# A change to a kernel

A Trainium2 kernel in raw Bass. Each change is traced through the code before it is run; then its result is given, and at the end why.

## The inputs

From the reference program:

~~~python
kernel_name = 'mk_pixart_resid_d2_seqx_r8_f3f431'
~~~

The reference program's inputs, by name, type and shape:

~~~text
x: float32 [4, 512, 128]
cond_1024: float32 [4, 128]
ctx_1024: float32 [4, 77, 128]
mask_BxS_bf0: bool [4, 512]
mask_BxS2_bf0: bool [4, 77]
L0_xcond_q_mu: float32 [1, 1, 128]
L0_xcond_q_logsig: float32 [1, 1, 128]
L0_xcond_lnkv_g: float32 [128]
L0_xcond_lnkv_b: float32 [128]
L0_xcond_lnq_g: float32 [128]
L0_xcond_lnq_b: float32 [128]
L0_xcond_lnm_g: float32 [128]
L0_xcond_lnm_b: float32 [128]
L0_xcond_lnp_g: float32 [128]
L0_xcond_lnp_b: float32 [128]
L0_xcond_wk: float32 [128, 128]
L0_xcond_bk: float32 [128]
L0_xcond_wv: float32 [128, 128]
L0_xcond_bv: float32 [128]
L0_xcond_wq: float32 [128, 128]
L0_xcond_bq: float32 [128]
L0_xcond_wu: float32 [128, 128]
L0_xcond_bu: float32 [128]
L0_xcond_w1: float32 [128, 128]
L0_xcond_b1: float32 [128]
L0_xcond_w2: float32 [128, 128]
L0_xcond_b2: float32 [128]
L0_ffn_w_g: float32 [128, 8]
L0_ffn_c_fc: float32 [8, 128, 512]
L0_ffn_c_proj: float32 [8, 512, 128]
L1_xcond_n1_w: float32 [6, 256, 128]
L1_xcond_n1_b: float32 [6, 256]
L1_xcond_n2_w: float32 [6, 256, 128]
L1_xcond_n2_b: float32 [6, 256]
L1_xcond_n3_w: float32 [6, 256, 128]
L1_xcond_n3_b: float32 [6, 256]
L1_xcond_qkv_w: float32 [6, 384, 128]
L1_xcond_so_w: float32 [6, 128, 128]
L1_xcond_cq_w: float32 [6, 128, 128]
L1_xcond_ck_w: float32 [6, 128, 128]
L1_xcond_cv_w: float32 [6, 128, 128]
L1_xcond_co_w: float32 [6, 128, 128]
L1_xcond_f1_w: float32 [6, 512, 128]
L1_xcond_f1_b: float32 [6, 512]
L1_xcond_f2_w: float32 [6, 128, 512]
L1_xcond_f2_b: float32 [6, 128]
L1_ffn_ln1_w: float32 [128]
L1_ffn_ln1_b: float32 [128]
L1_ffn_w1: float32 [512, 128]
L1_ffn_b1: float32 [512]
L1_ffn_ln2_w: float32 [512]
L1_ffn_ln2_b: float32 [512]
L1_ffn_w2: float32 [128, 512]
L1_ffn_b2: float32 [128]
~~~

## The kernel

This version passes the check below. Parts that the changes do not touch are left out, as marked.

~~~python
from contextlib import ExitStack, contextmanager
import numpy as np
import concourse.bass as bass
from concourse import mybir
ALU = mybir.AluOpType
ACT = mybir.ActivationFunctionType
AX = mybir.AxisListType
F32 = mybir.dt.float32
BF16 = mybir.dt.bfloat16
I32 = mybir.dt.int32
U8 = mybir.dt.uint8
P = 128
B, S, D = 4, 512, 128
TB = S // P
T = B * TB
N_CTX = 77
NC_ALL = B * N_CTX
SLOT_STEPS = 3
EXPERTS, HID, TOP_K = 8, 512, 2
AT_ONCE = 4
# ... lines 21 to 23 left out
LAYERS, HEADS, HD = 6, 16, 8
PAIRS = HEADS // 2
GROUPS = HEADS // 4
UNITS = B * GROUPS
# ... lines 28 to 34 left out
PRODUCTS = 6
ROWS_HEAD = HD * PRODUCTS
ROW_MASK = 2 * ROWS_HEAD
ROW_SHIFT = ROW_MASK + 1
ROWS_MAX = ROW_SHIFT
ROWS_ALL = ROW_SHIFT + 6
# ... lines 41 to 59 left out
def row_moments(dve, chain, rows, tiles, st, first=0):
# ... lines 61 to 67 left out
def root_seed(dve, chain, n, tiles, st, first=0):
# ... lines 69 to 72 left out
def root_step(dve, chain, n, tiles, st, first=0):
# ... lines 74 to 81 left out
    for _ in range(ROOT_STEPS):
        chain.link(root_step(dve, chain, n, tiles, st))
def normalise_batch(dve, chain, out, rows, b, st):
    first = b * TB
    row_moments(dve, chain, rows, TB, st, first)
    root_seed(dve, chain, P, TB, st, first)
    for _ in range(ROOT_STEPS):
# ... lines 89 to 97 left out
def stage(nc):
    with ExitStack() as ctx:
# ... lines 100 to 105 left out
        for i, number in enumerate(numbers):
            if i == 0 or numbers[i - 1] != number - 1:
                first = number
            if i + 1 == len(numbers) or numbers[i + 1] != number + 1:
                nc.gpsimd.sem_clear(range(first, number + 1))
        nc.all_engine_barrier()
def load_and_prepare(nc, a, m, sem):
    x_in, ctx_in, mats, rows_in, consts = sem("x_in"), sem("ctx_in"), sem("mats_in"), sem("rows_in"), sem("consts_in")
    ident, ident0, lnx, lnc, ctx_ps, ctx_sb, kv_ps, kv_sb = (sem(n) for n in (
# ... lines 115 to 118 left out
    with nc.Block() as block:
        @block.sync
        def _(sp):
            sp.dma_start(m.x[:], a["x"].rearrange("b (t p) d -> p (b t) d", p=P)).then_inc(x_in, 16)
            sp.dma_start(m.ctx[0:N_CTX], a["ctx"].rearrange("b n d -> n b d")).then_inc(ctx_in, 16)
# ... lines 124 to 138 left out
            for i in range(2):
                sp.dma_start(m.k6[ROW_SHIFT:ROWS_ALL, i], m.shift_rows[:]).then_inc(shift_out, 16)
            for b in range(B):
                sp.dma_start(m.kc6[ROW_SHIFT:ROWS_ALL, b, :, 0:N_CTX], m.shift_rows[:, :, 0:N_CTX]).then_inc(shift_out, 16)
                sp.dma_start(m.kc6[ROW_MASK:ROW_MASK + 1, b, :, 0:N_CTX],
                             a["neg_cmask"][b:b + 1, :].unsqueeze(1).to_broadcast([1, HEADS, N_CTX])).then_inc(shift_out, 16)
# ... lines 145 to 147 left out
        def _(pool):
            chain = Chain(pool, pch)
            pool.memset(m.ident[:], 0.0).then_inc(ident0, 1)
            pool.wait_ge(ident0, 1)
            pool.affine_select(out=m.ident[:], in_=m.ident[:], compare_op=ALU.not_equal, fill=1.0, base=0,
                               pattern=[[-1, P]], channel_multiplier=1).then_inc(ident, 1)
            pool.wait_ge(ident, 1)
            pool.tensor_copy(m.ident_bf[:], m.ident[:]).then_inc(ident, 1)
# ... lines 156 to 169 left out
            pool.memset(m.kc6[:].rearrange("p b h n -> p (b h n)").bitcast(F32), 0.0).then_inc(stack0, 1)
# ... lines 171 to 178 left out
        def _(act):
# ... lines 180 to 192 left out
            nc.scalar.copy(m.slot_v[0:N_CTX, :, 0:D], m.ps[0:N_CTX, 4, :].rearrange("n (b d) -> n b d", b=B)).then_inc(kv_sb, 1)
        @block.tensor
        def _(pe):
            pe.wait_ge(ident, 2)
# ... lines 197 to 235 left out
def slot_step(nc, a, m, sem):
# ... lines 237 to 240 left out
    with nc.Block() as block:
# ... lines 242 to 246 left out
        def _(pe):
# ... lines 248 to 254 left out
            def queries(b):
# ... lines 256 to 284 left out
        def _(act):
            for k in range(B + 2):
# ... lines 287 to 295 left out
                if b >= 0:
                    act.wait_ge(mx, b + 1)
                    nc.scalar.activation(m.attn[0:N_CTX, b, :], m.ps[0:N_CTX, 4 + b % 2, :], ACT.Exp, bias=m.negmx[0:N_CTX, b:b + 1],
                                         scale=scale, accum_out=m.psum_rows[0:N_CTX, b:b + 1]).then_inc(probs, 1)
        @block.vector
        def _(dve):
# ... lines 302 to 307 left out
            for b in range(B):
                dve.wait_ge(logits, b + 1)
                chain.link(nc.vector.reduce_max(m.rowmx[0:N_CTX, b:b + 1], m.ps[0:N_CTX, 4 + b % 2, :], AX.X))
                nc.vector.tensor_scalar(m.negmx[0:N_CTX, b:b + 1], m.rowmx[0:N_CTX, b:b + 1], -scale, None, ALU.mult).then_inc(mx, 1)
# ... lines 312 to 393 left out
def route_tokens(nc, a, m, sem):
    (dch, hat, turned, xt, logit, first, second, counted, wg_in, gate) = [sem(n) for n in (
# ... lines 396 to 398 left out
    with nc.Block() as block:
# ... lines 400 to 429 left out
        def _(dve):
# ... lines 431 to 441 left out
            for k, chosen in enumerate((first, second)):
                chain.link(nc.vector.tensor_reduce(top[:, k, :], rest[:], AX.X, ALU.max))
                chain.link(nc.vector.tensor_tensor(pick[:], rest[:], top[:, k, :].unsqueeze(2).to_broadcast(by_e), ALU.is_equal))
                chain.link(nc.vector.tensor_tensor(pick[:], pick[:], m.prefer[:].unsqueeze(1).to_broadcast(by_e), ALU.mult))
                chain.link(nc.vector.tensor_reduce(m.best[:], pick[:], AX.X, ALU.max))
                chain.link(nc.vector.tensor_tensor(m.onehot[:, k], pick[:], m.best[:].unsqueeze(2).to_broadcast(by_e), ALU.is_equal))
# ... lines 448 to 457 left out
            nc.vector.tensor_tensor(m.gate[:], m.gate[:], m.best[:].unsqueeze(2).to_broadcast(by_e), ALU.subtract).then_inc(gate, 1)
# ... lines 459 to 461 left out
            chain.link(nc.vector.tensor_tensor(m.gate[:], m.gate[:], m.best[:].unsqueeze(2).to_broadcast(by_e), ALU.mult))
            dve.wait_ge(counted, 2)
            for k in range(TOP_K):
# ... lines 465 to 468 left out
                else:
                    chain.link(nc.vector.tensor_copy(run[:, 0:1, :], m.total[:].unsqueeze(1)))
                for t in range(1, T):
                    chain.link(nc.vector.tensor_tensor(run[:, t, :], run[:, t - 1, :], tot[:, t - 1, :], ALU.add))
                chain.link(nc.vector.tensor_tensor(m.total[:], run[:, T - 1, :], tot[:, T - 1, :], ALU.add))
# ... lines 474 to 479 left out
def some_experts(nc, a, m, sem, turn):
    (h_ps, h_sb, o_ps, o_sb, share) = [sem(n) for n in ("ex_h_ready", "ex_h", "ex_out_ready", "ex_added", "ex_share")]
    w_in = [sem(f"ex_weights{u}") for u in range(AT_ONCE)]
    steps = [(u, b) for u in range(AT_ONCE) for b in range(B)]
    with nc.Block() as block:
# ... lines 485 to 492 left out
        def _(pe):
            def up(i):
                u, b = steps[i]
# ... lines 496 to 502 left out
            def down(i):
                u, b = steps[i]
# ... lines 505 to 512 left out
            for i in range(len(steps) + 1):
                if i < len(steps):
# ... lines 515 to 518 left out
        def _(act):
            for i in range(len(steps)):
# ... lines 521 to 526 left out
        def _(dve):
            nc.vector.tensor_copy(m.share2[:], m.share[:, bass.ts(turn, AT_ONCE), :]).then_inc(share, 1)
            dve.wait_ge(share, 1)
            for i, (u, b) in enumerate(steps):
# ... lines 531 to 557 left out
def store_query_parts(sp, dst, parts, stored):
    sp.dma_start(dst[:, 0:3, :], parts[:, 0:3, :]).then_inc(stored, 16)
    sp.dma_start(dst[:, 3:5, :], parts[:, 0:2, :]).then_inc(stored, 16)
    sp.dma_start(dst[:, 5:6, :], parts[:, 0:1, :]).then_inc(stored, 16)
def store_key_parts(sp, dst, parts, stored):
    n = parts.shape[2]
    sp.dma_start(dst[:, 0:3, :], parts[:, 0:1, :].to_broadcast([P, 3, n])).then_inc(stored, 16)
    sp.dma_start(dst[:, 3:5, :], parts[:, 1:2, :].to_broadcast([P, 2, n])).then_inc(stored, 16)
    sp.dma_start(dst[:, 5:6, :], parts[:, 2:3, :]).then_inc(stored, 16)
def attend(nc, a, m, sem, layer):
    (w_in, w_rest, p_ada_ps, p_ada, p_dch, p_turned, p_xn, p_q_ps, p_read, p_rot, p_hi, p_low, p_mid, p_lo, p_v_ps, p_v_sb) = [
        sem(f"sp_{n}") for n in ("weights", "weights_rest", "ada_ready", "ada", "dve", "turned", "xn", "qk_ready", "qk_read",
                                     "rotated", "high", "less_high", "middle", "low", "v_ready", "v")]
    p_out = [sem(f"sp_stored{i}") for i in range(4)]
    p_norm = COLS["n1"][0]
    p_rounds = [(w, w + "r", b) for b in range(B) for w in "qk"]
    (kq0, kq1, s_ready, s_read, maxima, mt_ps, mt_sb, m_rows, st_ready, probs, pv, sums_ready, inverted, widened, u_sb, spread, on,
# ... lines 575 to 577 left out
    (x_ada_ps, x_ada, x_v_ps, x_v, x_stats, x_hat, x_turned, x_xn, x_ps, x_read, x_rot, x_hi, x_low, x_mid, x_lo, x_stored, x_stacked, pch,
# ... lines 579 to 581 left out
        "moments")]
    kq, kq_first = (kq0, kq1), sem("sa_stacked_first")
    turn_bank, product_banks = 4, ((0, 1), (2, 6))
    x_rows, (x_q, x_swap, x_left) = m.hat[:, 0:TB, :], [m.hat[:, i * TB:(i + 1) * TB, :].rearrange("p t d -> p (t d)") for i in (1, 2, 3)]
    x_parts = m.xnT[:, 1:B, :].rearrange("p b n -> p (b n)").bitcast(BF16).rearrange("p (c n) -> p c n", n=S)[:, 0:3]
    last_round = B
    t_rows = m.big[:, 4 * S:5 * S].rearrange("p (t d) -> p t d", t=TB)
    t_q, t_swapped, t_left = (m.big[:, lo * S:(lo + 1) * S] for lo in (5, 6, 7))
    t_xn = m.big[:, 8 * S:9 * S]
    t_parts = m.big[:, 9 * S:9 * S + 3 * S // 2].bitcast(BF16).rearrange("p (c n) -> p c n", c=3)
    def x_width(r):
        return S if r else NC_ALL
    def of_context(r, *views):
        return [v[:, 0:x_width(r)] if r else v[:, 0:NC_ALL].rearrange("p (b n) -> p b n", b=B) for v in views]
    def table(r, v):
        return v[:] if r else v[:, 0:N_CTX].unsqueeze(1).to_broadcast([P, B, N_CTX])
    wo = w_of(m, "so")
    scale = float(np.float32(1.0) / np.float32(np.sqrt(HD)))
    st_bank, s_bank, pv_bank, aux = 0, 3, 6, 7
    steps = 4 * TB
    total = UNITS * steps
    ahead = 28
    turn_at, gather_at, spread_at, project_at = 6, 9, 12, 14
# ... lines 605 to 611 stand in the diff
        "weighted", "sums", "sums_inverted", "inverse_widened", "unit_copied", "inverse_spread", "unit_done", "projected", "added", "dve",
        "stacked2", "mask_row")]
    c_kq = (c_kq0, c_kq1, c_kq2)
    c_q6 = (m.q6[:, 0], m.q6[:, 1], m.q6_third)
    c_wo = w_of(m, "co")
# ... lines 617 to 643 stand in the diff
    with nc.Block() as block:
        @block.sync
        def _(sp):
            sp.dma_start(m.w[:, 0:W_FIRST], a["w"][layer][:, 0:W_FIRST]).then_inc(w_in, 16)
            sp.dma_start(m.cols[:], a["cols"][layer]).then_inc(w_in, 16)
            sp.dma_start(m.w[:, W_FIRST:W_COLS], a["w"][layer][:, W_FIRST:W_COLS]).then_inc(w_rest, 16)
            sp.dma_start(m.f2b[:], a["f2_b"][layer].partition_broadcast(P)).then_inc(w_rest, 16)
            def load(b):
                for i in (2 * b, 2 * b + 1):
                    sp.wait_ge(p_out[i % 4], 48 * (i // 4 + 1))
                if b >= 2:
                    sp.wait_ge(st_ready, (b - 1) * GROUPS * steps)
                if b == 0:
                    load_pairs(b, 0, 2, kq_first)
                load_pairs(b, 0 if b else 2, PAIRS, kq[b % 2])
            def load_pairs(b, i0, i1, loaded):
                src = a["queries"][b].rearrange("(i r) c n -> (r c) i n", i=PAIRS)
                sp.dma_start(m.q6[0:ROW_MASK, b % 2, i0:i1], src[:, i0:i1]).then_inc(loaded, 16)
                src = a["keys"][b].rearrange("(i u r) c n -> u (r c) i n", u=2, r=HD)
                for u in range(2):
                    dst = m.k6[u * ROWS_HEAD:(u + 1) * ROWS_HEAD, b % 2].rearrange("r (i u) n -> r u i n", u=2)[:, u]
                    sp.dma_start(dst[:, i0:i1], src[u][:, i0:i1]).then_inc(loaded, 16)
                sp.dma_start(m.k6[ROW_MASK:ROW_MASK + 1, b % 2, 2 * i0:2 * i1],
                             a["neg_mask"][b:b + 1, :].unsqueeze(1).to_broadcast([1, 2 * (i1 - i0), S])).then_inc(loaded, 16)
            def store(r):
                if r < last_round:
                    sp.wait_ge(x_lo, r + 1)
                else:
                    sp.wait_ge(t_lo, 1)
                if r == 0:
# ... lines 674 to 701 stand in the diff
                    sp.wait_ge(st_ready, (B - 1 + b) * GROUPS * steps)
                elif b == 2:
                    sp.wait_ge(o_ps, B)
                else:
                    sp.wait_ge(c_st_ready, (b - 2) * c_steps)
                sp.dma_start(c_q6[b % 3][0:ROW_MASK], a["queries"][b].rearrange("(i r) c n -> (r c) i n", i=PAIRS)).then_inc(c_kq[b % 3], 16)
            def c_shift(b):
                sp.wait_ge(c_mt_sb, b + 1)
# ... lines 710 to 719 stand in the diff
            c_load(3)
            c_shift(2)
            c_shift(3)
        @block.tensor
        def _(pe):
            def max_scores(at):
                n, qt, h = at // steps, at % steps // 4, at % 4
# ... lines 727 to 729 left out
                elif at == steps or (at % (GROUPS * steps) == 0):
# ... lines 731 to 733 left out
                nc.tensor.matmul(m.ps[:, s_bank + at % 3, :], m.q6[0:ROWS_MAX, b % 2, 2 * g + h // 2, qt * P:(qt + 1) * P],
# ... lines 735 to 740 left out
            def turn_maxima(n):
                pe.wait_ge(maxima, n + 1)
                take_aux(mt_sb, n + 1)
# ... lines 744 to 747 left out
            def shifted_scores(at):
                n, kt, j = at // steps, at % steps // 4, at % 4
                b, g = n // GROUPS, n % GROUPS
                if at % steps == 0:
                    pe.wait_ge(m_rows, 16 * (n + 1))
                if at >= 3:
                    pe.wait_ge(probs, at - 2)
                nc.tensor.matmul(m.ps[:, st_bank + at % 3, :], m.k6[:, b % 2, 4 * g + j, kt * P:(kt + 1) * P],
                                 m.q6[:, b % 2, 2 * g + j // 2, :], start=True, stop=True).then_inc(st_ready, 1)
            def weigh_values(quad):
                n, kt = quad // TB, quad % TB
                b, g = n // GROUPS, n % GROUPS
                pe.wait_ge(probs, 4 * (quad + 1))
                if kt == 0 and n >= 1:
                    pe.wait_ge(u_sb, n)
                for j in range(4):
                    last = nc.tensor.matmul(m.ps[32 * j:32 * j + 32, pv_bank, :], m.vaug[:, b, kt, 4 * g + j, :], m.probs[:, quad % 2, j, :],
                                            start=(kt == 0), stop=(kt == TB - 1))
                last.then_inc(pv, 1)
            def gather_sums(n):
                pe.wait_ge(u_sb, n + 1)
                take_aux(inverted, n + 1)
                for t in range(TB):
                    last = nc.tensor.transpose(m.ps[:, aux, t * P:(t + 1) * P], m.unit[:, n % 2, t * P:(t + 1) * P], m.ident[:])
                last.then_inc(sums_ready, 1)
            def spread_inverse(n):
                pe.wait_ge(widened, n + 1)
                take_aux(on, n + 1)
                for t in range(TB):
                    last = nc.tensor.transpose(m.ps[:, aux, t * P:(t + 1) * P], m.inverse[:, n % 2, t, :, :].rearrange("p h r -> p (h r)"),
                                               m.ident[:])
# ... lines 779 to 788 left out
            def context_values():
                take_aux(x_v, 1)
                for b in range(B):
                    last = nc.tensor.matmul(m.ps[0:N_CTX, aux, b * D:(b + 1) * D], m.ctxT[:, b * N_CTX:(b + 1) * N_CTX], w_of(m, "cv"),
# ... lines 793 to 800 left out
            def turn_state(r):
                if r < last_round:
# ... lines 803 to 806 left out
                rows = x_rows if r < last_round else t_rows
                for t in range(TB):
                    last = nc.tensor.transpose(m.ps[:, aux, t * P:(t + 1) * P], rows[:, t, :], m.ident[:])
                last.then_inc(x_turned, 1)
            def product(r, half):
# ... lines 812 to 815 left out
                rhs = m.ctxT[:] if r == 0 else m.xnT[:, 0, :] if r < last_round else t_xn
# ... lines 817 to 822 left out
            def c_max_scores(at):
                b, qt, g = at // c_steps, at % c_steps // GROUPS, at % GROUPS
                if at % c_steps == 0:
                    pe.wait_ge(c_kq[b % 3], 16 * (b // 3 + 1))
                if at == 2 * c_steps:
                    pe.wait_ge(c_row_ones, 2)
                if at >= 2:
                    pe.wait_ge(c_s_read, at - 1)
                for h in range(4):
                    last = nc.tensor.matmul(m.ps[:, c_s_bank + at % 2, h * N_CTX:(h + 1) * N_CTX],
                                            c_q6[b % 3][0:ROWS_MAX, 2 * g + h // 2, qt * P:(qt + 1) * P],
                                            m.kc6[0:ROWS_MAX, b, 4 * g + h, 0:N_CTX], start=True, stop=True)
                last.then_inc(c_s_ready, 1)
# ... lines 836 to 842 left out
            def c_shifted_scores(at):
                b, h = at // c_steps, at % c_steps
# ... lines 845 to 848 left out
                nc.tensor.matmul(m.ps[:, c_st_bank + at % 3, :], m.kc6[:, b, h, :], c_q6[b % 3][:, h // 2, :],
                                 start=True, stop=True).then_inc(c_st_ready, 1)
            def c_weigh_values(quad):
                b, g = quad // GROUPS, quad % GROUPS
                pe.wait_ge(c_probs, 4 * (quad + 1))
                if quad >= 1:
                    pe.wait_ge(c_u_sb, quad)
                for j in range(4):
                    last = nc.tensor.matmul(m.ps[32 * j:32 * j + 32, c_pv_bank, :], m.vcaug[:, b, 4 * g + j, :],
                                            m.cprobs[quad % 2][:, j, :], start=True, stop=True)
                last.then_inc(c_pv, 1)
            def c_gather_sums(quad):
                pe.wait_ge(c_u_sb, quad + 1)
                c_take_aux(c_inverted, quad + 1)
                for t in range(TB):
                    last = nc.tensor.transpose(m.ps[:, aux0, t * P:(t + 1) * P],
                                               m.units[:, quad // GROUPS % 2, quad % GROUPS, t * P:(t + 1) * P], m.ident[:])
                last.then_inc(c_sums_ready, 1)
            def c_spread_inverse(quad):
                pe.wait_ge(c_widened, quad + 1)
                take_aux(c_on, quad + 1)
                for t in range(TB):
                    last = nc.tensor.transpose(m.ps[:, aux1, t * P:(t + 1) * P],
                                               m.inverses[:, quad % GROUPS, 4 * t:4 * t + 4, :].rearrange("p h r -> p (h r)"), m.ident[:])
                last.then_inc(c_spread, 1)
            def c_project_out(b):
                pe.wait_ge(c_on, GROUPS * (b + 1))
                c_take_aux(c_added, b + 1)
                for t in range(TB):
                    for g in range(GROUPS):
                        last = nc.tensor.matmul(m.ps[:, aux0, t * P:(t + 1) * P], m.units[:, b % 2, g, t * P:(t + 1) * P],
                                                c_wo[:, g * D:(g + 1) * D], start=(g == 0), stop=(g == GROUPS - 1))
# ... lines 881 to 886 left out
            for b in range(B):
# ... lines 888 to 891 left out
                for t in range(TB):
                    last = nc.tensor.transpose(m.ps[:, turn_bank + b % 2, t * P:(t + 1) * P], m.hat[:, b * TB + t, :], m.ident[:])
                last.then_inc(p_turned, 1)
            for i, (name, swapped, b) in enumerate(p_rounds):
# ... lines 896 to 909 left out
            for at in range(ahead):
                max_scores(at)
                if at == steps + 2:
                    pe.wait_ge(p_v_sb, B)
                    turn_maxima(0)
            pe.wait_ge(p_read, len(p_rounds))
            pe.wait_ge(w_rest, 32)
            for at in range(total + steps + 2):
                n, s = at // steps, at % steps
# ... lines 919 to 927 stand in the diff
                if s % 4 == 3 and 0 <= at // 4 - 1 < total // 4:
                    weigh_values(at // 4 - 1)
                if s == turn_at and n + 1 < UNITS:
                    turn_maxima(n + 1)
                if s == gather_at and n >= 1:
                    gather_sums(n - 1)
                if s == spread_at and n >= 1:
                    spread_inverse(n - 1)
                if project_at <= at % (GROUPS * steps) < project_at + TB and at > GROUPS * steps:
                    project_out(n // GROUPS - 1, at % (GROUPS * steps) - project_at)
# ... lines 938 to 941 left out
                if s == turn_state_last and n % 4 == 2 and 2 < n < UNITS:
                    turn_state(n // 4)
                if s in products_at and n % 4 == 3 and n < UNITS:
                    half = products_at.index(s)
                    take_aux(x_read, 2 * (n // 4) + half + 1)
# ... lines 947 to 952 stand in the diff
            for at in range(len(c_early), c_total + c_steps):
                b, s = at // c_steps, at % c_steps
                if at < c_total:
                    c_shifted_scores(at)
                for due in c_max_due(at):
                    c_max_scores(due)
# ... lines 959 to 966 left out
                if at == turn_state_at:
                    turn_state(last_round)
                if at in product_at:
                    half = product_at.index(at)
                    take_aux(t_swap, half + 1)
                    product(last_round, half)
                if at >= c_project_at and (at - c_project_at) % c_steps == 0:
                    c_project_out((at - c_project_at) // c_steps)
        @block.scalar
        def _(act):
            def copy_maxima(n):
                act.wait_ge(mt_ps, n + 1)
                if n >= 2:
                    act.wait_ge(m_rows, 16 * (n - 1))
                nc.scalar.copy(m.mt[0:12, n % 2, :], m.ps[0:12, aux, :].bitcast(BF16)[:, 0:S]).then_inc(mt_sb, 1)
# ... lines 982 to 986 left out
            def scale_shift(r):
# ... lines 988 to 992 left out
                nc.scalar.activation(m.xnT[:, 0, :] if r < last_round else t_xn, m.ps[:, aux, :], ACT.Identity, bias=m.ada[:, B + b:B + b + 1],
# ... lines 994 to 1000 left out
            def first_part(r, rotated, count):
                act.wait_ge(rotated, count)
                if r >= 1:
                    act.wait_ge(x_stored, 48 * r)
                n = x_width(r)
                parts, whole = (x_parts, x_q) if r < last_round else (t_parts, t_q)
                nc.scalar.copy(parts[:, 0, 0:n], whole[:, 0:n]).then_inc(x_hi, 1)
            def second_part(r, less_high, count):
                act.wait_ge(less_high, count)
                n = x_width(r)
                parts, left = (x_parts, x_left) if r < last_round else (t_parts, t_left)
                nc.scalar.copy(parts[:, 1, 0:n], left[:, 0:n]).then_inc(x_mid, 1)
# ... lines 1013 to 1017 left out
            def c_copy_unit(quad):
                b, g = quad // GROUPS, quad % GROUPS
                act.wait_ge(c_pv, quad + 1)
# ... lines 1021 to 1023 left out
            def p_first_part(i):
                act.wait_ge(p_rot, i + 1)
                if i >= 4:
                    act.wait_ge(p_out[i % 4], 48 * (i // 4))
                nc.scalar.copy(m.parts[:, i % 4, 0], m.rot[:, i % 2]).then_inc(p_hi, 1)
            def p_second_part(i):
                act.wait_ge(p_low, i + 1)
                nc.scalar.copy(m.parts[:, i % 4, 1], m.left[:, i % 2]).then_inc(p_mid, 1)
# ... lines 1032 to 1036 left out
            for i in range(len(p_rounds) + 1):
                if i < len(p_rounds):
                    p_first_part(i)
                if i < len(p_rounds) and p_rounds[i][0] == "k":
                    b = p_rounds[i][2]
                    act.wait_ge(p_v_ps, b + 1)
                    nc.scalar.copy(m.vaug[:, b, :, :, 0:HD], m.ps[:, aux, :].rearrange("p (t h d) -> p t h d", t=TB, d=HD)).then_inc(p_v_sb, 1)
# ... lines 1044 to 1046 left out
            act.wait_ge(p_lo, len(p_rounds))
            for at in range(total):
                n, s = at // steps, at % steps
# ... lines 1050 to 1059 left out
                if s == turn_at + 1 and n + 1 < UNITS:
                    copy_maxima(n + 1)
                if s == values_at + 2 and n == 1:
                    act.wait_ge(x_v_ps, 1)
                    nc.scalar.copy(m.vcaug[0:N_CTX, :, :, 0:HD],
                                   m.ps[0:N_CTX, aux, :].rearrange("n (b h d) -> n b h d", b=B, d=HD)).then_inc(x_v, 1)
                if s == part_at[0] and n % 4 == 3:
                    first_part(n // 4, x_rot, n // 4 + 1)
                if s == part_at[1] and n % 4 == 3:
                    second_part(n // 4, x_low, n // 4 + 1)
                if at == c_turn_first + 1:
                    act.wait_ge(m_rows, 16 * UNITS)
                    c_copy_maxima(0)
            copy_unit(UNITS - 1)
            act.wait_ge(x_stored, 48 * last_round)
            for at in range(c_total):
                b, s = at // c_steps, at % c_steps
# ... lines 1077 to 1081 left out
                if at == turn_state_at:
                    scale_shift(last_round)
                if at == product_at[1] + 2:
                    first_part(last_round, t_rot, 1)
                if at == product_at[1] + 5:
                    second_part(last_round, t_low, 1)
# ... lines 1088 to 1093 left out
            for quad in range((c_total - 1 - c_copy_at) // 4 + 1, c_total // 4):
                c_copy_unit(quad)
        @block.gpsimd
        def _(pool):
# ... lines 1098 to 1123 left out
            def widen(n):
                pool.wait_ge(inverted, n + 1)
                if n >= 2:
                    pool.wait_ge(spread, n - 1)
                nc.gpsimd.tensor_copy(m.inverse[:, n % 2].rearrange("p t h r -> p (t h) r"),
                                      m.invsum[:, 0].rearrange("p t h -> p (t h)").unsqueeze(2).to_broadcast([P, 4 * TB, 32])).then_inc(widened, 1)
            def p_less_first(i):
                pool.wait_ge(p_hi, i + 1)
                if i >= 2:
                    pool.wait_ge(p_lo, i - 1)
                nc.gpsimd.tensor_tensor(m.left[:, i % 2], m.rot[:, i % 2], m.parts[:, i % 4, 0],
                                        ALU.subtract).then_inc(p_low, 1)
            def p_third_part(i):
                pool.wait_ge(p_mid, i + 1)
                nc.gpsimd.tensor_tensor(m.parts[:, i % 4, 2], m.left[:, i % 2], m.parts[:, i % 4, 1],
                                        ALU.subtract).then_inc(p_lo, 1)
            for i in range(len(p_rounds) + 1):
                if i < len(p_rounds):
                    p_less_first(i)
                if i >= 1:
                    p_third_part(i - 1)
# ... lines 1145 to 1154 stand in the diff
            pool.wait_ge(o_ps, B)
            pool.wait_ge(x_lo, last_round)
            third = m.q6_third.rearrange("p i n -> p (i n)").bitcast(F32)
            pool.memset(third[ROW_MASK:P], 0.0).then_inc(c_row_ones, 1)
            pool.wait_ge(c_row_ones, 1)
            pool.memset(third[ROW_MASK:ROW_MASK + 1], TWO_ONES).then_inc(c_row_ones, 1)
            pool.wait_ge(c_row_ones, 2)
            for quad in range(c_total // 4):
                pool.wait_ge(c_inverted, quad + 1)
                if quad == 1:
                    pool.wait_ge(x_stored, 48 * (last_round + 1))
                if quad >= GROUPS:
                    pool.wait_ge(c_spread, quad - GROUPS + 1)
                g = quad % GROUPS
                nc.gpsimd.tensor_copy(m.inverses[:, g], m.invsum[:, g].rearrange("p t h -> p (t h)").unsqueeze(2)
                                      .to_broadcast([P, 4 * TB, 32])).then_inc(c_widened, 1)
        @block.vector
        def _(dve):
            chain = Chain(dve, dch)
            def row_maxima(at):
                dve.wait_ge(s_ready, at + 1)
                qt, h = at % steps // 4, at % 4
                nc.vector.reduce_max(m.maxima[:, qt, h:h + 1], m.ps[:, s_bank + at % 3, :], AX.X).then_inc(s_read, 1)
            def split_maxima(n):
                dve.wait_ge(s_read, (n + 1) * steps)
                if n >= 2:
                    dve.wait_ge(mt_ps, n - 1)
                parts, left = m.mparts[:, n % 2], m.maxima[:, :, 0:4].rearrange("p t (i u) -> p t u i", u=2)
                chain.link(nc.vector.tensor_copy(parts[:, :, :, 0], left))
                chain.link(nc.vector.tensor_tensor(left, left, parts[:, :, :, 0], ALU.subtract))
                chain.link(nc.vector.tensor_copy(parts[:, :, :, 1], left))
                nc.vector.tensor_tensor(parts[:, :, :, 2], left, parts[:, :, :, 1], ALU.subtract).then_inc(maxima, 1)
                dve.wait_ge(maxima, n + 1)
            def invert_sums(n):
# ... lines 1189 to 1191 left out
                nc.vector.reciprocal(m.invsum[:, 0], m.ps[:, aux, :].rearrange("p (t h r) -> p t h r", t=TB, h=4)[:, :, :, HD]).then_inc(inverted, 1)
                if n == UNITS - 1:
                    dve.wait_ge(inverted, UNITS)
                    dve.wait_ge(spread, UNITS - 2)
                    nc.vector.tensor_copy(m.inverse[:, n % 2].rearrange("p t h r -> p (t h) r"),
                                          m.invsum[:, 0].rearrange("p t h -> p (t h)").unsqueeze(2).to_broadcast([P, 4 * TB, 32])).then_inc(widened, 1)
# ... lines 1198 to 1228 left out
            def reduce_scores(at):
                row_maxima(at)
                if at % steps == steps - 1:
                    split_maxima(at // steps)
            c_chain = Chain(dve, c_dch)
            def c_row_maxima(at):
                dve.wait_ge(c_s_ready, at + 1)
                qt, g = at % c_steps // GROUPS, at % GROUPS
                nc.vector.tensor_reduce(m.maxima[:, qt, 4 * g:4 * g + 4],
                                        m.ps[:, c_s_bank + at % 2, 0:4 * N_CTX].rearrange("p (h n) -> p h n", h=4),
                                        AX.X, ALU.max).then_inc(c_s_read, 1)
            def c_split_maxima(b):
                dve.wait_ge(c_s_read, (b + 1) * c_steps)
                if b >= 1:
                    dve.wait_ge(c_mt_ps, b)
                parts, left = m.mcparts, m.maxima[:].rearrange("p t (i u) -> p t u i", u=2)
                c_chain.link(nc.vector.tensor_copy(parts[:, :, :, 0], left))
                c_chain.link(nc.vector.tensor_tensor(left, left, parts[:, :, :, 0], ALU.subtract))
                c_chain.link(nc.vector.tensor_copy(parts[:, :, :, 1], left))
                nc.vector.tensor_tensor(parts[:, :, :, 2], left, parts[:, :, :, 1], ALU.subtract).then_inc(c_maxima, 1)
                dve.wait_ge(c_maxima, b + 1)
            def c_invert_sums(quad):
                dve.wait_ge(c_sums_ready, quad + 1)
                if quad >= GROUPS:
                    dve.wait_ge(c_widened, quad - GROUPS + 1)
                nc.vector.reciprocal(m.invsum[:, quad % GROUPS],
                                     m.ps[:, aux0, :].rearrange("p (t h r) -> p t h r", t=TB, h=4)[:, :, :, HD]).then_inc(c_inverted, 1)
            def divide_group(quad):
                dve.wait_ge(c_spread, quad + 1)
                rows = m.units[:, quad // GROUPS % 2, quad % GROUPS, :]
# ... lines 1259 to 1263 left out
            def c_reduce_scores(at):
                c_row_maxima(at)
                if at % c_steps == c_steps - 1:
                    c_split_maxima(at // c_steps)
# ... lines 1268 to 1273 left out
            for i in range(len(p_rounds)):
# ... lines 1275 to 1278 left out
                nc.vector.tensor_tensor(m.rot[:, i % 2], m.ps[:, banks[0], :], m.cos[:], ALU.mult)
                nc.vector.tensor_tensor(m.swap[:, i % 2], m.ps[:, banks[1], :], m.sin[:], ALU.mult).then_inc(p_read, 1)
                dve.wait_ge(p_read, i + 1)
                nc.vector.tensor_tensor(m.rot[:, i % 2], m.rot[:, i % 2], m.swap[:, i % 2], ALU.add).then_inc(p_rot, 1)
            for at in range(ahead):
# ... lines 1284 to 1291 stand in the diff
                    invert_sums(n - 1)
                if s == spread_at and n >= 1:
# ... lines 1294 to 1299 stand in the diff
                    nc.vector.tensor_scalar(m.ada[:, B:2 * B], m.ps[:, aux, B:2 * B], m.cols[:, 3:4], None, ALU.add).then_inc(x_ada, 1)
                if n % 4 == 1 and 1 < n < UNITS:
                    batch_statistics(n // 4, s)
            dve.wait_ge(added, B)
            dve.wait_ge(x_hat, last_round - 1)
# ... lines 1305 to 1308 left out
            for at in range(c_total + c_steps):
                b, s = at // c_steps, at % c_steps
                for due in c_max_due(at):
                    c_reduce_scores(due)
# ... lines 1313 to 1316 left out
                if at in product_at:
                    half = product_at.index(at)
                    dve.wait_ge(x_ps, 2 * last_round + half + 1)
                    nc.vector.tensor_tensor((t_q, t_swapped)[half], m.ps[:, aux, :], (m.cos, m.sin)[half][:], ALU.mult).then_inc(t_swap, 1)
                if at == product_at[1] + 1:
                    dve.wait_ge(t_swap, 2)
                    nc.vector.tensor_tensor(t_q, t_q, t_swapped, ALU.add).then_inc(t_rot, 1)
                if at == product_at[1] + 4:
                    dve.wait_ge(x_hi, last_round + 1)
                    nc.vector.tensor_tensor(t_left, t_q, t_parts[:, 0], ALU.subtract).then_inc(t_low, 1)
                if at == product_at[1] + 7:
                    dve.wait_ge(x_mid, last_round + 1)
                    nc.vector.tensor_tensor(t_parts[:, 2], t_left, t_parts[:, 1], ALU.subtract).then_inc(t_lo, 1)
                if at >= c_project_at and (at - c_project_at) % c_steps == 0:
                    b = (at - c_project_at) // c_steps
# ... lines 1332 to 1343 left out
def feed_forward(nc, a, m, sem):
# ... lines 1345 to 1347 left out
    with nc.Block() as block:
        @block.tensor
        def _(pe):
# ... lines 1351 to 1355 left out
            def turn(b):
# ... lines 1357 to 1359 left out
                for t in range(TB):
                    last = nc.tensor.transpose(m.ps[:, 6 + b % 2, t * P:(t + 1) * P], m.hat[:, b * TB + t, :], m.ident[:])
# ... lines 1362 to 1406 left out
        def _(pool):
            pool.wait_ge(hat, 1)
            nc.gpsimd.tensor_tensor(m.state[:], m.state[:], m.f2b[:].unsqueeze(1).to_broadcast([P, T, D]), ALU.add).then_inc(biased, 1)
# ... lines 1410 to 1425 left out
def quantised_block(nc, a, m, sem):
# ... lines 1427 to 1431 left out
    def quantise(dve, chain, rows, width, t0, t1, out_bf):
        big = m.absmax[:, t0:t1]
        chain.link(nc.vector.tensor_reduce(big, rows[:, t0:t1, :], AX.X, ALU.max, apply_absolute_value=True))
        chain.link(nc.vector.tensor_scalar(big, big, LN_EPS, None, ALU.max))
        chain.link(nc.vector.reciprocal(m.qscale[:, t0:t1], big))
# ... lines 1437 to 1443 left out
    with nc.Block() as block:
# ... lines 1445 to 1514 left out
        def _(dve):
# ... lines 1516 to 1541 left out
            chain.link(nc.vector.tensor_tensor(m.hat[:], m.hat[:], m.frow[:, 0:D].unsqueeze(1).to_broadcast([P, T, D]), ALU.mult))
            chain.link(nc.vector.tensor_tensor(m.hat[:], m.hat[:], m.frow[:, D:2 * D].unsqueeze(1).to_broadcast([P, T, D]), ALU.add))
# ... lines 1544 to 1556 left out
            for b in range(B):
                rows = hid[:, b * TB:(b + 1) * TB, :]
                chain.link(nc.vector.tensor_tensor(rows, rows, m.frow[:, at + HID:at + 2 * HID].unsqueeze(1).to_broadcast([P, TB, HID]), ALU.mult))
                chain.link(nc.vector.tensor_tensor(rows, rows, m.frow[:, at + 2 * HID:at + 3 * HID].unsqueeze(1).to_broadcast([P, TB, HID]), ALU.add))
                quantise(dve, chain, hid[:], HID, b * TB, (b + 1) * TB, m.qhid).then_inc(q2, 1)
            chain.link(nc.vector.tensor_scalar(m.step[:], m.step[:], m.wmean[:, 1:2], None, ALU.mult))
            chain.link(nc.vector.tensor_tensor(m.x[:], m.x[:], m.frow[:, at + 3 * HID:at + 3 * HID + D].unsqueeze(1).to_broadcast([P, T, D]), ALU.add))
# ... lines 1564 to 1570 left out
def build(nc, a):
    with ExitStack() as ctx:
        def sb(name, shape, dt=F32):
            return ctx.enter_context(nc.sbuf_tensor(name, shape, dt))
        big = sb("big", [P, T * HID])
# ... lines 1576 to 1583 left out
        m.big = big
# ... lines 1585 to 1589 left out
        m.ident = sb("ident", [P, P])
# ... lines 1591 to 1610 left out
        m.cmask_u8 = sb("cmask_u8", [B, N_CTX], U8)
        m.negmask = sb("negmask", [B, S], BF16)
        m.negcmask = sb("negcmask", [B, N_CTX], BF16)
        m.shift_rows = big[0:6, 0:HEADS * S // 2].bitcast(BF16).rearrange("r (h n) -> r h n", h=HEADS)
        m.tri = sb("tri", [P, P], BF16)
        m.ones = sb("ones", [P, P], BF16)
        m.invsum = sb("invsum", [P, GROUPS, TB, 4])
# ... lines 1618 to 1621 left out
        m.qT = big[:, 0:B * S].rearrange("p (b n) -> p b n", b=B)
        m.attn = big[:, B * S:2 * B * S].rearrange("p (b n) -> p b n", b=B)
# ... lines 1624 to 1637 left out
        m.total = sb("total", [P, EXPERTS])
        m.share = sb("share", [P, EXPERTS, T])
        m.share2 = sb("share2", [P, AT_ONCE, T])
        m.hT = big[:, 0:2 * CH * S].rearrange("p (i c n) -> p i c n", i=2, c=CH)
        m.fc = big[:, 8 * S:8 * S + AT_ONCE * HID].rearrange("p (u n) -> p u n", u=AT_ONCE)
        m.proj = big[:, 8 * S + AT_ONCE * HID:8 * S + 2 * AT_ONCE * HID].rearrange("p (u c n) -> p u c n", u=AT_ONCE, c=CH)
# ... lines 1644 to 1648 left out
        m.kc6 = sb("kc6", [P, B, HEADS, P], BF16)
        m.q6 = sb("q6", [P, 2, PAIRS, S], BF16)
        m.vaug = vaug
        m.vcaug = sb("vcaug", [P, B, HEADS, 32])
        m.rot = big[:, 0:2 * S].rearrange("p (i n) -> p i n", i=2)
        m.left = big[:, 4 * S:6 * S].rearrange("p (i n) -> p i n", i=2)
        m.swap = big[:, 8 * S:10 * S].rearrange("p (i n) -> p i n", i=2)
        m.parts = big[:, 10 * S:16 * S].bitcast(BF16).rearrange("p (i c n) -> p i c n", i=4, c=3)
        m.probs = big[:, 0:8 * S].rearrange("p (i u n) -> p i u n", i=2, u=4)
        m.unit = big[:, 8 * S:10 * S].rearrange("p (i n) -> p i n", i=2)
        m.inverse = big[:, 10 * S:12 * S].rearrange("p (i t h r) -> p i t h r", i=2, t=TB, h=4)
        m.on = big[:, 12 * S:16 * S].rearrange("p (g n) -> p g n", g=GROUPS)
        m.units = big[:, 0:8 * S].rearrange("p (i g n) -> p i g n", i=2, g=GROUPS)
        m.inverses = big[:, 8 * S:12 * S].rearrange("p (g t r) -> p g t r", g=GROUPS, r=32)
        m.q6_third = big[:, 12 * S:16 * S].bitcast(BF16).rearrange("p (i n) -> p i n", i=PAIRS)
        m.cprobs = (m.xnT, m.hat[:].rearrange("p t d -> p (t d)").rearrange("p (j n) -> p j n", j=4))
        m.maxima = sb("maxima", [P, TB, HEADS])
        m.mcparts = sb("mcparts", [P, TB, 2, 3, PAIRS], BF16)
        m.mct = sb("mct", [3 * HEADS, 2, S], BF16)
        m.mparts = sb("mparts", [P, 2, TB, 2, 3, 2], BF16)
        m.mt = m.mct[0:12]
        m.hid = big[:].rearrange("p (t n) -> p t n", t=T)
# ... lines 1671 to 1698 left out
def rotary_tables():
    half = HD // 2
# ... lines 1701 to 1704 left out
def lay_out(i):
    swap = np.arange(D).reshape(HEADS, 2, HD // 2)[:, ::-1].reshape(D)
    i = {k: np.asarray(v) for k, v in i.items()}
    L0, L1, F = "L0_xcond_", "L1_xcond_", "L1_ffn_"
    def out_rows(w):
        r = np.zeros((4, 32, GROUPS, D), np.float32)
        r[:, 0:HD] = w.T.reshape(GROUPS, 4, HD, D).transpose(1, 2, 0, 3)
# ... lines 1712 to 1738 left out
SCRATCH = {"neg_mask": ((B, S), BF16), "neg_cmask": ((B, N_CTX), BF16), "queries": ((B, P, PRODUCTS, S), BF16),
           "keys": ((B, P, PRODUCTS, S), BF16), "ctx_keys": ((P, PRODUCTS, NC_ALL), BF16)}
# ... lines 1741 to 1751 left out
~~~

## The check

Each version is built for the chip and then run in the instruction-level simulator with its race detector on. The run must end, and the outputs must be finite and agree with the reference within bounds. A version can fail by a data race, a semaphore race, a deadlock, NaN or inf, wrong values, a read of memory that it has not written, or a refusal by the build. The simulator fills memory that was never written with NaN and refuses most reads of bytes that still belong to an earlier tile.

## Change 1, to the kernel above

~~~diff
--- before.py
+++ after.py
@@ -605,7 +605,7 @@
     values_at, gain_at = 3, 15
     turn_state_last = 15
     products_at = (2, 4)
-    part_at = (12, 14)
+    part_at = (13, 15)
     (c_kq0, c_kq1, c_s_ready, c_s_read, c_maxima, c_mt_ps, c_mt_sb, c_m_rows, c_st_ready, c_probs, c_pv, c_sums_ready, c_inverted, c_widened, c_u_sb, c_spread, c_on,
      c_o_ps, c_added, c_dch, c_kq2, c_row_ones) = [sem(f"ca_{n}") for n in (
         "stacked0", "stacked1", "max_scores", "max_read", "maxima", "shift_turned", "shift_copied", "shift_rows", "scores", "probs",
@@ -617,27 +617,24 @@
     c_st_bank, c_s_bank, c_pv_bank, aux0, aux1 = 0, 3, 5, 6, 7
     c_steps = HEADS
     c_total = B * c_steps
-    c_ahead = 26
     c_turn_at = 7
-    turn_state_at, product_at = 5, (6, 8)
-    c_max_from = total - 20
-    c_turn_first = total - 3
-    c_max_next = total + steps + 2 - c_steps // 2
+    turn_state_at, product_at = 10, (11, 13)
+    c_max_from = total - 24
+    c_turn_first = total - 6
+    c_max_next = total + spread_at
     c_early = {total + 10: 0, total + 11: 1, total + 13: 2, total + 15: 3, total + 16: 4}
     c_weigh_at, c_copy_at, c_gather_at, c_spread_at, c_project_at = 6, 7, 9, 13, 28
     def c_max_early(at):
         if c_max_from <= at < c_max_from + c_steps:
-            return [at - c_max_from]
-        first = c_steps + 2 * (at - c_max_next)
-        return [first, first + 1] if at >= c_max_next else []
+            return range(at - c_max_from, at - c_max_from + 1)
+        first = c_steps + 3 * (at - c_max_next)
+        return range(first, min(first + 3, 2 * c_steps)) if at >= c_max_next else ()
     def c_max_due(at):
-        late, first = 10, 2 * c_steps
-        due = at + c_ahead
-        if at < late:
-            return []
-        if first + 2 * (at - late) < due:
-            return [first + 2 * (at - late), first + 2 * (at - late) + 1]
-        return [due] if due < c_total else []
+        for b, late in ((2, 10), (3, 28)):
+            first = b * c_steps + 2 * (at - late)
+            if b * c_steps <= first < (b + 1) * c_steps:
+                return range(first, first + 2)
+        return ()
     def group_at(at, lag):
         quad, rest = (at - lag) // 4, (at - lag) % 4
         return quad if rest == 0 and 0 <= quad < c_total // 4 else None
@@ -674,28 +671,6 @@
                     store_key_parts(sp, a["ctx_keys"], x_parts[:, :, 0:NC_ALL], x_stored)
                 else:
                     store_query_parts(sp, a["queries"][r - 1], x_parts if r < last_round else t_parts, x_stored)
-            for i, (name, _, b) in enumerate(p_rounds):
-                sp.wait_ge(p_lo, i + 1)
-                to_dram = store_query_parts if name == "q" else store_key_parts
-                to_dram(sp, a["queries" if name == "q" else "keys"][b], m.parts[:, i % 4], p_out[i % 4])
-                if i in (2, 4):
-                    load(i // 2 - 1)
-            sp.wait_ge(w_rest, 32)
-            for n in range(UNITS):
-                sp.wait_ge(mt_sb, n + 1)
-                b, g = n // GROUPS, n % GROUPS
-                sp.dma_start(m.q6[ROW_SHIFT:ROWS_ALL, b % 2, 2 * g:2 * g + 2, :], m.mt[:, n % 2, :]).then_inc(m_rows, 16)
-                if g == 0 and 1 <= b < B - 1:
-                    load(b + 1)
-                if n % 4 == 2 and n >= 6:
-                    store(n // 4 - 1)
-                if n == 7:
-                    sp.wait_ge(x_stored, 48)
-                    src = a["ctx_keys"].rearrange("(i u r) c (b n) -> u b (r c) i n", u=2, r=HD, b=B)
-                    for b in range(B):
-                        for u in range(2):
-                            dst = m.kc6[u * ROWS_HEAD:(u + 1) * ROWS_HEAD, b, :, 0:N_CTX].rearrange("r (i u) n -> r u i n", u=2)[:, u]
-                            sp.dma_start(dst, src[u, b]).then_inc(x_stacked, 16)
             def c_load(b):
                 sp.wait_ge(x_stored, 48 * (b + 2))
                 if b < 2:
@@ -710,10 +685,33 @@
                 if b == 2:
                     sp.wait_ge(c_row_ones, 2)
                 sp.dma_start(c_q6[b % 3][ROW_SHIFT:ROWS_ALL], m.mct[:, b % 2, :]).then_inc(c_m_rows, 16)
-            c_load(0)
+            for i, (name, _, b) in enumerate(p_rounds):
+                sp.wait_ge(p_lo, i + 1)
+                to_dram = store_query_parts if name == "q" else store_key_parts
+                to_dram(sp, a["queries" if name == "q" else "keys"][b], m.parts[:, i % 4], p_out[i % 4])
+                if i == 2:
+                    load(0)
+            sp.wait_ge(w_rest, 32)
+            for n in range(UNITS):
+                if n == UNITS - 2:
+                    c_load(0)
+                sp.wait_ge(mt_sb, n + 1)
+                b, g = n // GROUPS, n % GROUPS
+                sp.dma_start(m.q6[ROW_SHIFT:ROWS_ALL, b % 2, 2 * g:2 * g + 2, :], m.mt[:, n % 2, :]).then_inc(m_rows, 16)
+                if g == 0 and b < B - 1:
+                    load(b + 1)
+                if n % 4 == 2 and n >= 6:
+                    store(n // 4 - 1)
+                if n == 7:
+                    sp.wait_ge(x_stored, 48)
+                    src = a["ctx_keys"].rearrange("(i u r) c (b n) -> u b (r c) i n", u=2, r=HD, b=B)
+                    for b in range(B):
+                        for u in range(2):
+                            dst = m.kc6[u * ROWS_HEAD:(u + 1) * ROWS_HEAD, b, :, 0:N_CTX].rearrange("r (i u) n -> r u i n", u=2)[:, u]
+                            sp.dma_start(dst, src[u, b]).then_inc(x_stacked, 16)
             c_shift(0)
+            c_load(1)
             store(last_round - 1)
-            c_load(1)
             c_load(2)
             c_shift(1)
             store(last_round)
@@ -919,9 +917,9 @@
                 if at == c_max_from:
                     pe.wait_ge(s_read, total)
                     pe.wait_ge(x_stacked, 16 * 2 * B)
-                for due in c_max_early(at):
-                    c_max_scores(due)
                 if at < total:
+                    for due in c_max_early(at):
+                        c_max_scores(due)
                     shifted_scores(at)
                 if at + ahead < total:
                     max_scores(at + ahead)
@@ -947,6 +945,9 @@
                     product(n // 4, half)
                 if at == c_turn_first:
                     c_turn_maxima(0)
+                if at >= total:
+                    for due in c_max_early(at):
+                        c_max_scores(due)
                 if at in c_early:
                     pe.wait_ge(probs, total)
                     c_shifted_scores(c_early[at])
@@ -1145,10 +1146,9 @@
             for i in range(4):
                 pool.wait_ge(p_out[i], 48 * len(range(i, len(p_rounds), 4)))
             for n in range(1, UNITS):
+                widen(n - 1)
                 if n % 4 == 3:
                     rotate(n // 4)
-                widen(n - 1)
-                if n % 4 == 3:
                     split(n // 4)
                 if n % 4 == 1 and n > 1:
                     normalise_batch(n // 4)
@@ -1284,8 +1284,9 @@
                 reduce_scores(at)
             for at in range(total + steps + 2):
                 n, s = at // steps, at % steps
-                for due in c_max_early(at):
-                    c_reduce_scores(due)
+                if at < total:
+                    for due in c_max_early(at):
+                        c_reduce_scores(due)
                 if at + ahead < total:
                     reduce_scores(at + ahead)
                 if s == gather_at and n >= 1:
@@ -1294,6 +1295,9 @@
                     divide_unit(n - 1)
                 if at % (GROUPS * steps) == project_at + TB - 1 and at > GROUPS * steps:
                     add_to_state(n // GROUPS - 1)
+                if at >= total:
+                    for due in c_max_early(at):
+                        c_reduce_scores(due)
                 if s == gain_at and n == 1:
                     dve.wait_ge(x_ada_ps, 1)
                     nc.vector.tensor_scalar(m.ada[:, 0:B], m.ps[:, aux, 0:B], m.cols[:, 2:3], 1.0, ALU.add, ALU.add)
~~~

### Trace

1. Hunks in order.
- `part_at` (12,14)→(13,15): the Activation queue's `first_part`/`second_part`; x_hi, x_mid, `x_parts`.
- `turn_state_at, product_at` 5,(6,8)→10,(11,13): `t_xn`, `t_q`, `t_swapped`, `t_left`, `t_parts`, bank 7, semaphores t_swap, t_rot, t_low, t_lo.
- `c_max_from` 236→232, `c_turn_first` 253→250, `c_max_next` 266→268, and new `c_max_early`/`c_max_due`: banks 3 and 4, c_s_ready, c_s_read, `m.maxima`.
- SP: `load(1)` moves from i == 4 to n = 0; `c_load(0)` moves to n = 14; `c_load(1)` moves before `store(3)`.
- PE and DVE: for at >= 256 the early context maxima come later in the iteration.
- Pool: `widen(n - 1)` moves ahead of `rotate`.

2. Coverage of the maxima. steps = 16, UNITS = 16, total = 256. `c_max_early` at 232..247 gives 0..15. From 268, `first` = 16, 19, 22, 25, 28, 31, and the last trip is cut to 31 at 273, the final trip of range(274). `c_max_due` gives 32..47 at 10..17 and 48..63 at 28..35. At 28, b=2 gives 68, which is rejected. All 64 appear once and in order.

3. Do context maxima at 232 collide with self maxima? The last `reduce_scores(255)` is at 227, and PE waits `s_read, total` at 232. `m.maxima` is written by DVE only, and `split_maxima` ends with its own wait on `maxima`. This closes.

4. SP: `load(1)` at n = 0 waits p_out[2] and p_out[3] >= 48 while rounds 6 and 7 may add to them. Round 6 starts only after `act.wait_ge(p_out[i % 4], 48 * (i // 4))`, so the first 48 can only come from round 2. Key/query batch 1 is first used by `max_scores(64)`, at = 36. This closes.

5. `c_load(0)` at n = 14 waits x_stored 96 (stores 0 and 1, issued at n = 6 and 10) and st_ready 3·64 = 192. PE needs only row shifts through unit 11 to reach 192, all issued. Slot 0 of `q6` was last read by batch 2, ending at 191. `c_load(1)` waits x_stored 144 (store(2), n = 14) and st_ready 256. PE needs it at 268, and nothing before at = 255 needs store(3). No cycle.

6. PE and DVE tail. At 268, `spread_inverse(15)` precedes c_max 16..18 on PE, and DVE does `divide_unit(15)` and then reduces 16..18. c_max 18 waits c_s_read 17, which DVE supplies. At 273, `project_out` precedes c_max 31, and DVE's `add_to_state` precedes its reduction. Same order on both sides; closes.

7. Turn at 250: c_maxima reaches 1 after at 247. Activation copies at 251 after `m_rows, 16 * UNITS`; SP has unit 15's shift after mt_sb 16 (at 231) and store(2). `spread_inverse(14)` at 252 comes after. No cycle.

8. Pool: `widen(n-1)` needs inverted n, from gather at s = 9. `rotate` then feeds `first_part` at s = 13. PE at s = 9 needs nothing from Activation at s = 13. Closes.

9. Moved final round. `t_xn = m.big[:, 8 * S:9 * S]`. `m.inverses = big[:, 8 * S:12 * S]` with g = 4, t = 16, r = 32, so `inverses[:, 0]` is 16·32 = 512 = S floats, exactly 8S..9S. Does the pool's write to it stay clear of `t_xn`?
- Pool, quad 0: `pool.wait_ge(c_inverted, 1)`, then `tensor_copy(m.inverses[:, g], ...)`. The x_stored wait is only for quad == 1.
- c_inverted 1 comes from DVE after `c_sums_ready`, from `c_gather_sums(0)`. With c_gather_at = 9 and `group_at`, quad 0 falls at at = 9. The call lines are left out, but the constants give that position.
- Old: `scale_shift(last_round)` at 5, products reading `t_xn` at 6 and 8, all ahead of the gather at 9 in PE order.
- New: `scale_shift` writes `t_xn` at 10, and products read `rhs = ... t_xn` at 11 and 13. The gather at 9 already releases the pool.
So the pool write to 8S..9S and the Activation write to the same bytes have only PE's gather in common before them. Nothing printed orders one after the other. PE's read in `product(4, 0)` at 11 is likewise unordered with the pool write. Part of `scale_shift` is left out, but it is unchanged, and it had no reason to wait on c_widened when it ran at 5. The Trainium skill's overview says engines run in parallel and only semaphores order them.

10. Could a hidden ordering save the values? `c_spread_inverse(0)` at 13 waits c_widened 1 and reads `inverses[:, 0]`; the product's second half, also at 13, needs `t_xn` in the same bytes. Both contents are wanted from 10 to 13, so ordering the two writes could not save both.

11. Next guard: pool quad 1 waits `x_stored, 48 * 5` = 240, so it needs `store(4)`, which waits `t_lo, 1`. DVE raises t_lo at `product_at[1] + 7`: formerly 15, now 20. Spread quad 1 falls at 13 + 4 = 17: PE waits c_widened 2 there, and `divide_group(1)` waits c_spread 2. If DVE divides at that same lag, it cannot reach 20. The cycle is pool → SP → DVE → PE → pool. Activation's `second_part` at 18 also lies behind scores PE has not issued. A hang therefore follows too, but at step 17, after the overlap at 9..11.

12. Other `t_` buffers: `units` slot 1 (4S..8S) is first written by the copy of quad 4 at 7 + 16 = 23, later than 20, so it adds no earlier fault.

13. Weighing. The SP moves, maxima schedule and pool swap close. Moving the last round to 10, 11, 13 breaks the reuse of `big`: `t_xn` against `inverses[:, 0]` is unordered on every schedule and comes first, around at 9..11. The hang through t_lo at 20 against spread 1 at 17 comes behind it. With a race detector watching accesses, the forecast is a data race in SBUF, with a deadlock as the main alternative.

Verdict before the run: it fails with a data race (chance of passing: 3 in 100).

### Result

The version failed with a data race.

~~~text
RaceCondition: Single-core race (core 0)
WRITE(big) without proper synchronization with prior op WRITE(big) which is Pool instruction #149, but this WRITE is only synchronized with Pool instructions through #148.
Prior Instruction I-6203 :  PL TensorCopy wait:S[ca_sums_inverted]>=1 out=[dt.float32@big_set+4096:[[8192, 128], [1, 512]]] in=[dt.float32@invsum_set:[[64, 128], [1, 16], [0, 32]]]  update:S[ca_inverse_widened]++1
Current Instruction I-5820 : ACT Activation wait:S[cp_products]>=8 out=[dt.float32@big_set+4096:[[8192, 128], [1, 512]]] in=[dt.float32@ps_set+3584:[[4096, 128], [1, 512]], dt.float32@ada_set+7:[[8, 128], [1, 1]], dt.float32@ada_set+3:[[8, 128], [1, 1]], 0] func=ActivationFunctionType.Identity  update:S[cp_xn]++1
~~~

## Trying a fix

Step 9 found this: `big_set+4096` is 8S, Pool #149 (I-6203) is the quad 0 copy into `inverses[:, 0]`, and I-5820 is the `t_xn` write, synchronized only through Pool #148. The `turn_state_at, product_at` line is the fault; restoring it also removes step 11's cycle.

~~~diff
--- before.py
+++ after.py
@@ -619,5 +619,5 @@
     c_total = B * c_steps
     c_turn_at = 7
-    turn_state_at, product_at = 10, (11, 13)
+    turn_state_at, product_at = 5, (6, 8)
     c_max_from = total - 24
     c_turn_first = total - 6
~~~

Both products then read `t_xn` before `c_gather_sums(0)` at 9, so the Pool copy comes after them through the semaphores. `t_lo` returns to 15, ahead of the quad 1 spread at 17, which removes the cycle. The other hunks stay: all 64 context maxima are still issued in order, and the SP moves look free of cycles. The remaining risk is a second fault in the reordered tail or in left-out lines that share bank 7. Chance of passing: 86 in 100.

The patched version passed the check.

The run confirms that the race is gone in the simulator; the patched version was not run on a chip. It cures the fault: the order comes from the schedule again, with no added wait. It gives up the later final round, so that part of the change is lost. Step 11's cycle was never run, since the race stopped the failing version. No run tested the remaining hunks one by one.

## Why change 1 failed

The rule is the one that step 9 takes from the Trainium skill's page "Trainium Architecture — The Big Picture": engines run in parallel, and only semaphores order them. The message shows the two writes without such an order. With 5 and (6, 8), PE had read `t_xn` for the last time before it issued the gather that releases Pool, so program order on PE, then `c_sums_ready` to DVE and `c_inverted` to Pool, protected the bytes. A chip would be harmed too, because the products at 11 and 13 can read inverse sums, or the spread can read `t_xn`.

The trace in hindsight. Step 9 decided it, since the byte ranges and the gather at 9 follow from the constants. The result settles its doubt about the left-out part of `scale_shift`: no wait there ordered the write after Pool's copy. Step 10 rests on an inference: the call of `c_spread_inverse` is not printed, but the only lines left out of that PE loop stand before the product, so in iteration 13 the spread comes first.

Step 11's hang is likely but not run. Its numbers recount (240, 15 to 20, spread of quad 1 at 17), while the lag of `divide_group` is left out. The patched version keeps the `x_stored` wait and has t_lo at 15 again, and its run ended without a deadlock.

To carry over. When a change moves a stage that borrows part of a shared buffer, recompute the byte ranges of every view over it and check that its writes and reads are still ordered against the other writer; here the last read had to precede the signal that releases that writer. Check as well that every wait on the moved stage's result can still be met without the work that the wait blocks.
